# A change to a kernel

A Trainium2 kernel in raw Bass. Each change is traced through the code before it is run; then its result is given, and at the end why.

## The inputs

From the reference program:

~~~python
kernel_name = 'mk_gnn_resnorm_d4_gnn_r8_260f5a'
~~~

The reference program's inputs, by name, type and shape:

~~~text
x: float32 [1250, 512]
src: int32 [21250]
dst: int32 [21250]
edge_attr_4: float32 [21250, 4]
edge_attr_8: float32 [21250, 8]
L0_gnn_W_gat: float32 [512, 512]
L0_gnn_att_src: float32 [8, 64]
L0_gnn_att_dst: float32 [8, 64]
L0_gnn_gat_bias: float32 [512]
L0_gnn_bn_gamma: float32 [512]
L0_gnn_bn_beta: float32 [512]
L0_gnn_W_skip: float32 [512, 512]
L0_gnn_b_skip: float32 [512]
L1_gnn_W_up0: float32 [128, 128]
L1_gnn_W_up1: float32 [128, 128]
L1_gnn_W_mlp1: float32 [8, 64]
L1_gnn_W_mlp2: float32 [64, 64]
L1_gnn_W_mlp3: float32 [64, 64]
L1_gnn_W_mlp4: float32 [64, 512]
L1_gnn_W_out0: float32 [256, 128]
L1_gnn_W_out1: float32 [256, 128]
L2_gnn_W: float32 [512, 512]
L2_gnn_a: float32 [1024, 1]
L2_gnn_base_w: float32 [512, 512]
L2_gnn_spline_w: float32 [512, 512, 8]
L3_gnn_w: float32 [512, 1024]
~~~

## The kernel

This version passes the check below. Parts that the changes do not touch are left out, as marked.

~~~python
import numpy as np
import concourse.bass as bass
from concourse import mybir
from contextlib import ExitStack
N, D, E = 1250, 512, 21250
H, C = 8, 64
MUL, HID = 128, 64
NP, NB = 125, 10
KT = D // 128
EC = E // NP
GT = 4
GS = GT * 128
# ... lines 13 to 15 left out
R_DL, R_SRCF, R_SRCI, R_Y, R_F = 0, 1, 2, 4, 8
NEG = -1.0e30
# ... lines 18 to 50 left out
HB = NB // 2
# ... lines 52 to 55 left out
        self.eng, self.sem, self.n, self.i, self.per, self.at = eng, sem, 0, None, 0, 0
# ... lines 57 to 69 left out
        self.i, self.per, self.at = i, per, 0
# ... lines 71 to 73 left out
        self.i, self.at = None, 0
def build(nc, a, out):
# ... lines 76 to 83 left out
    with ctx:
# ... lines 85 to 88 left out
        def sem(name):
            return ctx.enter_context(nc.semaphore(name))
# ... lines 91 to 110 left out
        sel_r = sb("sel_r", [128, 2 * H])
# ... lines 112 to 115 left out
        ident = sb("ident", [128, 128])
        upper = sb("upper", [128, 128])
        ones = sb("ones", [128, 192])
# ... lines 119 to 122 left out
        epsc = sb("epsc", [128, 1])
# ... lines 124 to 136 left out
        def at(off, shape, dt=f32):
            size = int(np.prod(shape[1:]))
            words = size if dt in (f32, f32r, i32, u32) else (size + 1) // 2
            assert off + words <= ARENA
            v = arena[:shape[0], off:off + words]
            if dt != f32:
                v = v.bitcast(dt)
            if len(shape) == 3:
                v = v.rearrange("p (a b) -> p a b", a=shape[1])
            if len(shape) == 4:
                v = v.rearrange("p (a b c) -> p a b c", a=shape[1], b=shape[2])
            return v
        PS = ctx.enter_context(nc.psum_tensor("PS", [128, 8, 512], f32))
# ... lines 150 to 159 left out
        EMP = NT // 4
# ... lines 161 to 180 left out
        sc = sb("sc", [NP, NB, 2 * H])
# ... lines 182 to 184 left out
        uv = sb("uv", [NP, NB, 2 * H])
# ... lines 186 to 237 left out
        w_up0, w_up1 = at(25504, [128, MUL]), at(25632, [128, MUL])
        w_m4 = at(25952, [128, 4 * MUL])
        w_o0, w_o1 = at(26464, [128, 2, MUL]), at(26720, [128, 2, MUL])
        msgT = at(10240, [128, 8, NDB * DB])
        gidx = sb("gidx", [128, 2, TP], u32)
# ... lines 243 to 256 stand in the diff
        rden2 = at(21700, [128, N])
        Psum = at(25500, [NP, N])
        w_sp = at(12500, [128, 2, KT * D])
        basis_at = [at(o, [128, KT * HB * NP]) for o in (27000, 5000)]
# ... lines 261 to 291 left out
        s_cols_cp = sem("s_cols_cp")
# ... lines 293 to 325 left out
        s_l2_agg = sem("s_l2_agg")
        s_l2_cp = sem("s_l2_cp")
# ... lines 328 to 332 left out
        s_mt_cp = sem("s_mt_cp")
# ... lines 334 to 349 left out
        s_r4_ps = sem("s_r4_ps")
        s_psum_ok = sem("s_psum_ok")
# ... lines 352 to 367 left out
        s_skip_ps = sem("s_skip_ps")
        s_sort_ok = sem("s_sort_ok")
        s_lane_ok = sem("s_lane_ok")
        s_lane_cp = sem("s_lane_cp")
# ... lines 372 to 378 stand in the diff
        s_t_ok = sem("s_t_ok")
        s_tot_ok = sem("s_tot_ok")
        s_tpw_ps = sem("s_tpw_ps")
        s_uv2_in = sem("s_uv2_in")
# ... lines 383 to 398 left out
        s_r4_cp = sem("s_r4_cp")
# ... lines 400 to 410 left out
        s_y1_cp = sem("s_y1_cp")
# ... lines 412 to 453 left out
        mm_no = {key: k + 1 for k, key in enumerate(products_in_order())}
        silu_no = {key: k + 1 for k, key in enumerate(silus_in_order())}
        def hid3_of(m):
            return hid3_end if m >= NM - 2 else hid3
        def hid2(n):
            return hid2_of[n // 2 % 2][:, n % 2, :]
        def kview(w):
            return w.rearrange("(k p) n -> p k n", p=128)
# ... lines 462 to 467 stand in the diff
        def _(sp):
            sp.dma_start(dsti, a["dst"].rearrange("(p e) -> p e", p=NP)).then_inc(s_dst_in, 16)
            sp.dma_start(srci, a["src"].rearrange("(p e) -> p e", p=NP)).then_inc(s_rec_in, 16)
            sp.dma_start(a4, a["edge_attr_4"].rearrange("(p e) k -> p e k", p=NP)).then_inc(s_rec_in, 16)
# ... lines 472 to 474 left out
            for q, name in enumerate(("L0_gnn_att_src", "L0_gnn_att_dst")):
# ... lines 476 to 480 left out
            flat = recs.rearrange("(q p e) k -> q p (e k)", p=128, e=EMP)
            for q in range(NQ):
                sp.dma_start(flat[q], empty.rearrange("p e k -> p (e k)")).then_inc(s_recs_clear, 16)
# ... lines 484 to 491 left out
            for q, name in enumerate(("L0_gnn_gat_bias", "L0_gnn_bn_gamma", "L0_gnn_bn_beta")):
# ... lines 493 to 497 left out
            def load_row(h):
                sp.dma_start(as_b[:, h % 2, :], as_rows[h:h + 1, :].to_broadcast([NP, N])).then_inc(s_asb_in0, 16)
# ... lines 500 to 513 left out
            for q in range(2):
                sp.dma_start(UV[:, 1, q, :], uv_rows[1 + q * H:2 + q * H, :].to_broadcast([NP, N])).then_inc(s_uv_in1, 16)
            with sp.Fori(0, H // 2 - 1) as i:
                for par in range(2):
                    sp.wait_ge(s_uv_free, i * 2 + (par + 3))
                    for q in range(2):
                        sp.dma_start(UV[:, par, q, :], uv_rows[bass.ds(i * 2 + (par + 2 + q * H), 1), :].to_broadcast([NP, N]))\
# ... lines 521 to 556 left out
            sp.wait_ge(s_psum_ok, NB)
# ... lines 558 to 583 left out
        def _(pool):
            pool.memset(upper[:], 1.0)
            pool.memset(ident[:], 0.0)
            pool.memset(ones[:], 1.0)
            pool.memset(epsc[:], EPS)
# ... lines 589 to 594 left out
            pool.memset(wa2[:], 0.0)
# ... lines 596 to 609 left out
            pool.affine_select(out=ident[:], in_=ident[:], compare_op=ALU.not_equal, fill=1.0, base=0,
# ... lines 611 to 620 left out
            for h in range(HROWS + 2, H):
                pool.wait_ge(s_asb_free, h + 1)
                pool.nop(nofuse=True)
                pool.dma_start(as_b[:, h % 2, :], as_rows[h:h + 1, :].to_broadcast([NP, N]))\
# ... lines 625 to 656 left out
            pool.dma_start(rrow[0:C, :], rec_rows[H - 2:H - 1, :].to_broadcast([C, N])).then_inc(s_den_io, 16)
# ... lines 658 to 690 left out
        def _(pe):
# ... lines 692 to 699 left out
            t.matmul(PS[:, 1, 64:64 + NDB], ones[:NP, 0:128], tot_e[:], start=True, stop=True).then_inc(s_order_ps, 1)
            def count_order():
                pe.wait_ge(s_tot_ok, 2)
                t.matmul(PS[:NP, 0, 0:NBK], upper[:NP, :NP], tot, start=True, stop=True)
                t.matmul(PS[:, 0, 32:32 + NBK], ones[:NP, 0:128], tot, start=True, stop=True).then_inc(s_order_ps, 1)
# ... lines 705 to 727 left out
            def quad_rows(w, xt, q, bank, done):
                n0, n1 = q * 512, min(N, (q + 1) * 512)
                for k in range(KT):
                    ins = t.matmul(PS[32 * k:32 * k + 32, bank, 0:n1 - n0], w[:, k, :], xt[:, k, n0:n1], start=True, stop=True,
                                   tile_position=(0, 32 * k))
                ins.then_inc(done, 1)
            def row_part(q):
                if q == 2:
                    pe.wait_ge(s_r4_cp, 2)
                pe.wait_ge(s_r4_cp, q + 1)
                n0, n1 = q * 512, min(N, (q + 1) * 512)
                t.matmul(PS[:2 * H, 2 + q % 2, 0:n1 - n0], sel_r[:NP], rows4[:, n0:n1], start=True, stop=True).then_inc(s_rows_ps, 1)
# ... lines 740 to 767 left out
            t.matmul(PS[:NBK, 3, 8:9], gbase[0:1, :], ones[0:1, 0:1], start=True, stop=True).then_inc(s_gc_ps, 1)
            for j in range(ROUNDS):
# ... lines 770 to 777 left out
                if j == ROUNDS - 3:
                    pe.wait_ge(s_r4_cp, 1)
                    quad_rows(wa, xT, 2, 2, s_r4_ps)
                if j == ROUNDS - 2:
                    pe.wait_ge(s_r4_cp, 3)
# ... lines 783 to 817 left out
            for n in range(NPAIR):
# ... lines 819 to 825 left out
                if n == SKIP0:
                    pe.wait_ge(s_cols_cp, 1)
                if n >= SKIP0 and (n - SKIP0) % 2 == 0 and (n - SKIP0) // 2 < NB * (KT + 1):
                    skip_part((n - SKIP0) // 2 // (KT + 1), (n - SKIP0) // 2 % (KT + 1) - 1)
            def max_rows(h):
                if h >= 2:
                    pe.wait_ge(s_asb_free, h + 1)
                for q in range(3):
                    n0, n1 = q * 512, min(N, (q + 1) * 512)
# ... lines 835 to 916 left out
            pe.wait_ge(s_uv2_in, 6)
            pe.wait_ge(s_hid_ok, silu_no[3, NM - 1])
            uv_transposes(uv, 2 * H, s_uvt_ps, 5)
            pe.wait_ge(s_uvrow_ok, 1)
            pe.wait_ge(s_hs1_ok, 1)
            def den_columns():
                pe.wait_ge(s_head_free, H + 2)
                for b in range(NB):
                    ins = t.matmul(PS[:NP, 7, b:b + 1], drow[C:C + 1, b * NP:(b + 1) * NP], ones[C:C + 1, 0:1],
                                   start=True, stop=True, tile_position=(C, 0))
                ins.then_inc(s_den_ps, 1)
            def rec_rows():
                pe.wait_ge(s_rrow_ok, H // 2 + 1)
                for b in range(NB):
                    ins = t.matmul(PS[C:2 * C, b // 4, (b % 4) * NP:(b % 4 + 1) * NP],
                                   rcol[:, 1, b:b + 1].to_broadcast([NP, C]), ident[:NP, :NP], start=True, stop=True,
                                   tile_position=(0, C))
                ins.then_inc(s_den_ps, 1)
            def products_of_head(i, par):
                pe.wait_ge(s_hs_ok, i * 2 + (par + 1))
                pe.wait_ge(s_head_free, i * 2 + (par + 1))
                for sblk in range(NB):
                    pe.wait_ge(s_p_ok, i * (2 * NB) + (par * NB + sblk + 1))
                    for q in range(3):
                        n0, n1 = q * 512, min(N, (q + 1) * 512)
                        ins = t.matmul(PS[:, 3 * par + q, 0:n1 - n0], hs[:, sblk, par * C:par * C + 2 * C],
                                       wt[:, sblk % WR, n0:n1], start=(sblk == 0), stop=(sblk == NB - 1))
# ... lines 944 to 949 left out
            def back(b):
# ... lines 951 to 954 left out
                for k in range(KT):
                    ins = t.transpose(PS[:NP, 6 + b % 2, k * 128:(k + 1) * 128], OT[:, k, b * NP:(b + 1) * NP], ident[:])
                ins.then_inc(s_o_ps, 1)
            def x1_transposes(b):
# ... lines 959 to 961 left out
                for k in range(4):
                    src = x_sb[:, b, 0:MUL] if k == 0 else x_sb[:, b, MUL + k - 1:D:3]
                    ins = t.transpose(PS[:, 4 + b % 2, k * 128:k * 128 + NP], src, ident[:NP, :NP])
# ... lines 965 to 975 left out
            def w2_transposed(c):
                if c >= 1:
                    pe.wait_ge(s_wa_cp, KT + c + 1)
                for k in range(KT):
                    ins = t.transpose(PS[:, c % 2, k * 128:(k + 1) * 128], w_l2[:, k, c * 128:(c + 1) * 128], ident[:])
                ins.then_inc(s_wt_ps, 1)
            pe.wait_ge(s_gelu_ok, 1)
            for b in range(NB + 3):
                if b == 5:
                    pe.wait_ge(s_wl2_in, 32)
                    t.transpose(PS[:, 1, 0:2 * KT], a2r[:], ident[:2 * KT, :2 * KT]).then_inc(s_wt_ps, 1)
# ... lines 987 to 1002 left out
            def tpw(k, buf, n):
                pe.wait_ge(s_prod_ok, n + TP - 2)
                for q in range(2):
                    r = slice(q * HID, (q + 1) * HID)
                    t.matmul(PS[:, tpw_bank[(2 * k + q) % 4], :], h3[r, buf, k * 128:(k + 1) * 128], w_m4[r, :], start=True, stop=True,
                             tile_position=(q * HID, 0)).then_inc(s_tpw_ps, 1)
            def scat(m, n):
                pe.wait_ge(s_prod_ok, n + (TP + 1))
                pe.wait_ge(s_sel_ok, n + (2 * TP + 1))
                s, bank = m % 4, out_bank[m % 4]
                for v, quad, c0, c1, o0, start, stop in (
# ... lines 1014 to 1017 left out
                    w = (c1 - c0) * MUL
                    ins = t.matmul(PS[quad * DB:(quad + 1) * DB, bank, o0 * MUL:o0 * MUL + w], sel4[:, s, v * DB:(v + 1) * DB],
                                   prod[:, s, c0 * MUL:c1 * MUL], start=start, stop=stop, tile_position=(0, quad * DB))
# ... lines 1021 to 1039 left out
            def x2_transposes(b):
# ... lines 1041 to 1043 left out
                for k in range(KT):
                    ins = t.transpose(PS[:, 6 + b % 2, k * 128:k * 128 + NP], x_sb[:, b, k * 128:(k + 1) * 128], ident[:NP, :NP])
                ins.then_inc(s_xt_ps, 1)
            def msg_transposes(b):
                for h in range(2):
                    if b >= 2:
                        pe.wait_ge(s_mt_cp, 2 * (b - 2) + h + 1)
                    for k in range(4):
                        c0 = (4 * b + k) * 256 + h * 128
                        ins = t.transpose(PS[:, 2 * (b % 2) + h, k * 128:(k + 1) * 128], acc[:, c0:c0 + 128], ident[:])
                    ins.then_inc(s_mt_ps, 1)
            msg_transposes(0)
            for b in range(NB):
                if b + 1 < NB:
                    msg_transposes(b + 1)
                pe.wait_ge(s_mt_cp, 2 * (b + 1))
                if b == 0:
                    pe.wait_ge(s_wo_ok, 1)
                if b >= 2:
                    pe.wait_ge(s_y1_cp, b - 1)
                for q, pair in enumerate(((0, 7), (2, 4), (6, 1), (3, 5))):
                    for n, (c, w) in enumerate(zip(pair, (w_o0, w_o0) if q == 0 else (w_o1, w_o1))):
                        ins = t.matmul(PS[:NP, 4 + b % 2, q * MUL:(q + 1) * MUL], msgT[:, c, b * NP:(b + 1) * NP], w[:, n, :],
                                       start=(n == 0), stop=(n == 1))
# ... lines 1068 to 1130 stand in the diff
                                w[:, k * D:(k + 1) * D], start=(first and k == 0), stop=False, skip_group_check=True)
            def spline_step(half, i, par):
                slot = 1 - par
                pe.wait_ge(s_wsp_in0 if slot == 0 else s_wsp_in1, i * 16 + 16 * (4 * half + 1))
                pe.wait_ge(s_basis_ok, i * 2 + (NSPL * half + par + 1))
# ... lines 1136 to 1156 left out
            for i in range(NSPL // 2):
                for par in range(2):
                    spline_step(1, i, par)
                    if 2 * i + par == NSPL - 2:
                        pe.wait_ge(s_big_ok, 1)
                        t.matmul(PS[:NP, 0, 0:NB], upper[:NP, :NP], big[:], start=True, stop=True)
                        t.matmul(PS[:NP, 0, 16:16 + NB], ones[:NP, 0:NP], big[:], start=True, stop=True).then_inc(s_big_ps, 1)
            def x3_transposes(b):
# ... lines 1165 to 1167 left out
                for k in range(KT):
                    ins = t.transpose(PS[:, 1 + b % 2, k * 128:k * 128 + NP], x_sb[:, b, k * 128:(k + 1) * 128], ident[:NP, :NP])
# ... lines 1170 to 1173 left out
            for q in range(2):
                ins = t.matmul(PS[:, 0, 32 + q:33 + q], blist[:, q, :], ones[:NP, 0:1],
# ... lines 1176 to 1225 left out
        def _(act):
# ... lines 1227 to 1229 left out
            def ln_sqrt(layer, b):
                act.wait_ge(s_ln_var, (layer - 1) * NB + b + 1)
                A(rstd[:, b:b + 1], mv[:, b, 1:2], ACT.Sqrt, bias=epsc[:NP, :]).then_inc(s_ln_sd, 1)
            def evac_T(dst, done, copied, banks, n0, layer, then):
                if layer:
                    ln_sqrt(layer, 0)
                for b in range(NB):
                    if layer and b + 1 < NB:
                        ln_sqrt(layer, b + 1)
                    act.wait_ge(done, n0 + b + 1)
                    A(dst[:, :, b * NP:(b + 1) * NP],
                      PS[:, banks[b % 2], :].rearrange("p (k n) -> p k n", k=KT)[:, :, 0:NP], ACT.Copy).then_inc(copied, 1)
# ... lines 1242 to 1245 left out
            def evac_uv(dst, nr, b0, ok, done):
                act.wait_ge(done, 1)
                for q in range(3):
                    n0, n1 = q * 4 * NP, min(N, (q + 1) * 4 * NP)
                    ins = A(dst[:, n0:n1], PS[:nr, b0 + q, 0:n1 - n0], ACT.Copy)
                ins.then_inc(ok, 1)
            def scale_lanes(j):
# ... lines 1253 to 1255 left out
                for n in range(SB):
                    r, e, c = (j % SBUFS) * PR + n // 2, n % 2, j * SB + n
                    ins = A(lane_dl[:, r, :, e], lane_oh[:, r, :, e], ACT.Copy, scale=dl1[:, c:c + 1])
                ins.then_inc(s_lane_cp, 1)
            def gat_out(b):
                act.wait_ge(s_h_ps, b + 1)
                A(h_sb[:, b, :], PS[:NP, 6 + b % 2, :], ACT.Copy).then_inc(s_h_cp, 1)
            def w_transposed(c):
                act.wait_ge(s_wt_ps, c + 1)
                A(wgT[:, c, :], PS[:, 2 + c % 2, :], ACT.Copy).then_inc(s_wa_cp, 1)
            for b in range(NB):
                act.wait_ge(s_xt_ps, b + 1)
                A(xT[:, :, b * NP:(b + 1) * NP],
                  PS[:, 4 + b % 2, :].rearrange("p (k n) -> p k n", k=KT)[:, :, 0:NP], ACT.Copy).then_inc(s_xt_cp, 1)
# ... lines 1270 to 1275 left out
            A(wa[:, :, 0:2 * H], PS[:, 2, 0:KT * 2 * H].rearrange("p (k n) -> p k n", k=KT), ACT.Copy).then_inc(s_wa_cp, 1)
            for b in range(HB, NB - 2):
                gat_out(b)
            def quad_out(q, bank):
                n0, n1 = q * 512, min(N, (q + 1) * 512)
                act.wait_ge(s_r4_ps, q + 1)
                A(rows4[:, n0:n1], PS[:NP, bank, 0:n1 - n0], ACT.Copy).then_inc(s_r4_cp, 1)
            def rows_out(q):
                n0, n1 = q * 512, min(N, (q + 1) * 512)
                act.wait_ge(s_rows_ps, q + 1)
                A(rows16[:, n0:n1], PS[:2 * H, 2 + q % 2, 0:n1 - n0], ACT.Copy).then_inc(s_rows_cp, 1)
# ... lines 1287 to 1300 left out
            def counts_out(n):
# ... lines 1302 to 1305 left out
                A(cnt_ev[:, n % 3, :], psv, ACT.Copy).then_inc(s_cnt_left, 1)
            def skip_out(b):
                act.wait_ge(s_skip_ps, b + 1)
                A(x_sb[:, b, :], PS[:NP, 6 + b % 2, :], ACT.Copy).then_inc(s_skip_cp, 1)
            for n in range(NPAIR):
                counts_out(n)
                if n == 1:
                    act.wait_ge(s_cols_ps, 1)
                    A(sc[:].rearrange("p b n -> p (b n)"), PS[:NP, 6, 0:NB * 2 * H], ACT.Copy).then_inc(s_cols_cp, 1)
# ... lines 1315 to 1317 left out
            def cast_counts(b):
                if b >= 2:
                    act.wait_ge(s_cntt_ps, 3 * (b - 1))
                A(cnt_f[:, b % 2, :], cd[:, b, :], ACT.Copy).then_inc(s_cntf_ok, 1)
            act.wait_ge(s_cnt_flushed, NPAIR)
            cast_counts(0)
            for b in range(NB):
                if b + 1 < NB:
                    cast_counts(b + 1)
                for q in range(3):
                    u, j0, j1 = 3 * b + q, 4 * q, min(NB, 4 * q + 4)
                    act.wait_ge(s_cntt_ps, u + 1)
                    A(cnt_s[:, j0:j1, b * NP:(b + 1) * NP],
                      PS[:NP, 6 + u % 2, 0:(j1 - j0) * NP].rearrange("p (j n) -> p j n", n=NP), ACT.Copy).then_inc(s_cnts_cp, 1)
# ... lines 1332 to 1338 left out
            def feat_in(blk):
# ... lines 1340 to 1343 left out
                A(fT[:, blk % 2, 0:w], PS[:, 0, 0:w], ACT.Copy).then_inc(s_ft_cp, 1)
            def silu1(m):
                w, s = width(m // 2) * 128, 2 * m % 4
                act.wait_ge(s_mlp_ps, max(mm_no[1, 2 * m + 1], mm_no[2, 2 * m - 3] if m >= 2 else 0))
                A(hid1[:, s:s + 2, 0:w], PS[:, s:s + 2, 0:w], ACT.Silu, scale=sc0).then_inc(s_hid_ok, 1)
            def silu2(m):
                w = width(m // 2) * 128
                act.wait_ge(s_mlp_ps, max(mm_no[2, 2 * m + 1], mm_no[3, 2 * m - 3] if m >= 2 else 0))
                A(hid2_of[m % 2][:, :, 0:w], PS[:, 4:6, 0:w], ACT.Silu, scale=sc1).then_inc(s_hid_ok, 1)
            def silu3(m):
# ... lines 1354 to 1358 left out
                A(hid3_of(m)[:, s:s + 2, 0:w], PS[:, 6:8, 0:w], ACT.Silu, scale=sc1).then_inc(s_hid_ok, 1)
            def rows_in(dst, q, n):
                for c in range(3):
                    n0, n1 = c * 4 * NP, min(N, (c + 1) * 4 * NP)
                    act.wait_ge(s_uvt2_ps, n + 3 * q + c + 1)
                    A(dst[:, q, n0:n1], PS[:NP, 3 * q + c, 0:n1 - n0], ACT.Copy).then_inc(s_uv2_in, 1)
            def first_features(par):
                A(hs[:, :, par * 2 * C:par * 2 * C + C], h_sb.rearrange("p b (h c) -> p b h c", h=H)[:, :, par, :], ACT.Copy)\
# ... lines 1367 to 1384 left out
            A(expw[:], epsc[0:1, 0:1], ACT.Exp, scale=0.0)
            def evac_head(h, i, par, last=False):
# ... lines 1387 to 1391 left out
                ins = A(drow[num:num + 1, :], pv[den:den + 1, :], ACT.Copy)
                if last:
                    ins.then_inc(s_head_free, 1)
                A(OT[num:num + C, bass.ds(i, 1), :].rearrange("p a n -> p (a n)"), pv[num:num + C, :], ACT.Copy)\
                    .then_inc(s_head_free, 1)
            h5 = h_sb.rearrange("p b (h c) -> p b h c", h=H)
            def next_features(h, par):
                act.wait_ge(s_pv_done, h * NB + WR)
                c0 = (1 - par) * 2 * C
                A(hs[:, :, c0:c0 + C], h5[:, :, bass.ds(h + 1, 1), :].rearrange("p b h c -> p b (h c)"), ACT.Copy)\
                    .then_inc(s_hs_ok, 1)
            def act_head(h, par, before, fill):
                for sblk in range(NB):
                    act.wait_ge(s_t_ok, h * NB + (sblk + 1))
                    A(wt[:, sblk % WR, :], wt[:, sblk % WR, :], ACT.Exp, bias=c2[:, par, sblk:sblk + 1]).then_inc(s_e_ok, 1)
# ... lines 1407 to 1422 left out
            def gelu(k, n0):
                o_k = OT[:, k, n0:n0 + N // 2]
                return A(o_k, o_k, ACT.Gelu, scale=scl1[:, k:k + 1], bias=shf1[:, k:k + 1])
            for part, ks in enumerate((range(KT - 1), range(KT - 1, KT))):
                k0, k1 = ks[0], ks[-1] + 1
                act.wait_ge(s_var_ok, part + 1)
                A(scl1[:, k0:k1], mv1[:, k0:k1, 1], ACT.Sqrt, bias=epsc[:, :]).then_inc(s_bnsd_ok, 1)
# ... lines 1430 to 1436 left out
            def xup_out(b):
# ... lines 1438 to 1440 left out
                A(xup_st[:, b % 2, :], PS[:NP, 2 + b % 2, :], ACT.Copy, scale=float(MUL) ** -0.5).then_inc(s_xup_cp, 1)
                if b == 3:
                    act.wait_ge(s_wt_ps, KT + 2)
                    A(a2[:].rearrange("p q t -> p (q t)"), PS[:, 1, 0:2 * KT], ACT.Copy).then_inc(s_wa_cp, 1)
                if 4 <= b < 4 + KT:
                    act.wait_ge(s_wt_ps, KT + (b - 4) + 3)
                    A(w2T[:, b - 4, :], PS[:, b % 2, :], ACT.Copy).then_inc(s_wa_cp, 1)
            evac_T(xT1, s_xt_ps, s_xt_cp, (4, 5), NB, 1, xup_out)
            act.wait_ge(s_wt_ps, 2 * KT + 3)
            A(wa2[:, :, 0:2], PS[:, 5, 0:KT * 2].rearrange("p (k n) -> p k n", k=KT), ACT.Copy).then_inc(s_wa_cp, 1)
            act.wait_ge(s_w1_in, 16 * 6)
            A(w_o0[:, 1, :], w_o0[:, 1, :], ACT.Copy, scale=3.0 ** -0.5).then_inc(s_wo_ok, 1)
            def scaled_onehots(m, par, n, n4, group):
# ... lines 1454 to 1456 left out
                if m % 4 == 0:
# ... lines 1458 to 1463 left out
                    A(eq4[:, m // 4, :], eq4[:, m // 4, :], ACT.Relu, scale=-1.0, bias=1.0).then_inc(s_eq_ok, 1)
                    act.wait_ge(s_eq_ok, n4 + n4)
                act.wait_ge(s_scat_done, n + 1)
                for y in range(4):
                    ins = A(sel4[:, s, y * DB:(y + 1) * DB], eq4[:, m // 4, s * DB:(s + 1) * DB], ACT.Copy,
                            scale=gslot[:, par, c + R_Y + y:c + R_Y + y + 1])
# ... lines 1470 to 1474 left out
            def x2_in(b):
                act.wait_ge(s_xt_ps, 2 * NB + b + 1)
                A(xT2[:, :, b * NP:(b + 1) * NP],
                  PS[:, 6 + b % 2, :].rearrange("p (k n) -> p k n", k=KT)[:, :, 0:NP], ACT.Copy).then_inc(s_xt_cp, 1)
            m5 = msgT.rearrange("p (h j) (b n) -> p h j b n", h=2, n=DB)
            def msg_in(b):
                for h in range(2):
# ... lines 1482 to 1487 stand in the diff
                    ln_sqrt(2, b - 1)
# ... lines 1489 to 1529 stand in the diff
                av = aggT[:, :, half * HW:(half + 1) * HW]
                if half == 0:
                    act.wait_ge(s_aggT_ok, KT - 1)
                    A(as3(silu_at[0])[:, 0:KT - 1, :], av[:, 0:KT - 1, :], ACT.Silu).then_inc(s_silu_ok, 1)
# ... lines 1534 to 1538 left out
                with act.Fori(0, NSPL // 2) as i:
                    for par in range(2):
                        act.wait_ge(s_cslot_ok, i * 2 + (8 * half + par + 1))
                        A(as3(sv), av, ACT.Abs, scale=KAPPA / STEP, bias=cslot[:, par:par + 1]).then_inc(s_sv_ok, 1)
# ... lines 1543 to 1546 left out
            def z_out(b):
                act.wait_ge(s_z_ps, b + 1)
                A(z_hi[:NP, b, :], PS[:NP, ZB[b % len(ZB)], :], ACT.Copy).then_inc(s_z_cp, 1)
            def kept_counts(k):
                A(cnt50[:NP, k, :], cnt_s[:, k, :], ACT.Copy, scale=keep[:, k:k + 1]).then_inc(s_p3_ok, 1)
# ... lines 1552 to 1554 left out
            def x3_in(b):
                act.wait_ge(s_xt_ps, 3 * NB + b + 1)
                A(xT3[:, :, b * NP:(b + 1) * NP],
                  PS[:, 1 + b % 2, :].rearrange("p (k n) -> p k n", k=KT)[:, :, 0:NP], ACT.Copy).then_inc(s_xt_cp, 1)
# ... lines 1559 to 1579 left out
            A(big_z[:], big_zrow, ACT.Copy).then_inc(s_z_cp, 1)
# ... lines 1581 to 1583 left out
        def _(dve):
# ... lines 1585 to 1614 left out
            link(v.tensor_tensor_scan(gend_e[:], ones[:, :NDB], ngf_e[:], 0.0, ALU.mult, ALU.add))
# ... lines 1616 to 1620 left out
            link(v.tensor_copy(pair_e[:], base_e[:].unsqueeze(2).to_broadcast([NP, NDB, 2])))
# ... lines 1622 to 1624 left out
            link(v.tensor_tensor(as_pairs(val_s), as_pairs(cum_e), pair_e[:].unsqueeze(2).to_broadcast([NP, NDB, EC // 2, 2]),
# ... lines 1626 to 1628 left out
            while m > 1:
                hf = m // 2
                link(v.tensor_tensor(val_e[:, 0:hf, :], val_e[:, 0:hf, :], val_e[:, m - hf:m, :], ALU.add))
                m -= hf
# ... lines 1633 to 1658 left out
            link(v.tensor_tensor_scan(gend, ones[:, :NBK], ngf, 0.0, ALU.mult, ALU.add))
# ... lines 1660 to 1664 left out
            link(v.tensor_copy(pair_k[:], base.unsqueeze(2).to_broadcast([NP, NBK, 2])))
            val_s = val_k.bitcast(i16)
            link(v.tensor_tensor(as_pairs(val_s), as_pairs(cum_k), pair_k[:].unsqueeze(2).to_broadcast([NP, NBK, EC // 2, 2]), ALU.add))
            link(v.tensor_tensor(val_s, val_s, mask_k, ALU.mult))
            m = NBK
            while m > 1:
                hf = m // 2
                link(v.tensor_tensor(val_k[:, 0:hf, :], val_k[:, 0:hf, :], val_k[:, m - hf:m, :], ALU.add))
                m -= hf
# ... lines 1674 to 1678 left out
            v.tensor_reduce(sel_r[:], ident[:].rearrange("p (k r) -> p r k", k=KT)[:, 0:2 * H, :], X, ALU.add)
            dve.wait_ge(s_recs_clear, 16 * NQ)
            for j in range(ROUNDS):
                if j >= SBUFS:
                    dve.wait_ge(s_order_ps, 3 + j - SBUFS)
                rs = slice((j % SBUFS) * PR, (j % SBUFS + 1) * PR)
                def of_pairs(vals, width):
                    return vals[:, j * SB:(j + 1) * SB].rearrange("p (a t) -> p a t", t=2).unsqueeze(2)\
                        .to_broadcast([NP, PR, width, 2])
                def numbers(width):
                    return iota2[:NP, 0:2 * width].rearrange("p (c t) -> p c t", t=2).unsqueeze(1).to_broadcast([NP, PR, width, 2])
# ... lines 1690 to 1718 left out
            def dst_onehots(w):
                if w >= 2:
                    dve.wait_ge(s_cnt_ps, WP * (w - 1))
                v.tensor_tensor(oh_dst[:, w % 2 * WP:(w % 2 + 1) * WP],
                                iota2[:, 0:2 * NP].rearrange("p (c t) -> p c t", t=2).unsqueeze(1).to_broadcast([128, WP, NP, 2]),
                                srt_d[:, 2 * WP * w:2 * WP * (w + 1)].rearrange("p (a t) -> p a t", t=2).unsqueeze(2)
                                .to_broadcast([128, WP, NP, 2]), ALU.is_equal).then_inc(s_oha_ok, 1)
# ... lines 1726 to 1794 left out
            dve.wait_ge(s_uv2_in, 6)
# ... lines 1796 to 1891 left out
            def layernorm(layer, add, had=0):
                n0 = (layer - 1) * NB
                for b in range(NB + 1):
# ... lines 1895 to 1897 left out
                    if b >= 1:
                        dve.wait_ge(s_ln_sd, n0 + b)
# ... lines 1900 to 1902 left out
                dve.wait_ge(s_x_ok, n0 + NB)
# ... lines 1904 to 1909 left out
            for b in range(NB):
                d = cnt_s[:, b, b * NP:(b + 1) * NP]
                ins = v.tensor_tensor(d, d, ident[:NP, :NP], ALU.subtract)
# ... lines 1913 to 1924 left out
            def scalar_products(j):
# ... lines 1926 to 1930 left out
                v.tensor_tensor(pr[:, :, :, 0, :], w[:, :, :, 0, :], xg[:, :, 0:1, :].to_broadcast([128, 2, 2, MUL]), ALU.mult)
            def vector_products(j):
                xg, w, pr = of_pair(j)
                v.tensor_tensor(pr[:, :, :, 1:4, :], w[:, :, :, 1, :].unsqueeze(3).to_broadcast([128, 2, 2, 3, MUL]),
                                xg[:, :, 1:4, :].unsqueeze(2).to_broadcast([128, 2, 2, 3, MUL]), ALU.mult).then_inc(s_prod_ok, 2)
# ... lines 1936 to 1958 left out
            def add2(b):
                dve.wait_ge(s_y1_ps, b + 1)
                v.scalar_tensor_tensor(x_sb[:, b, 0:MUL], PS[:NP, 4 + b % 2, 0:MUL], oscale, x_sb[:, b, 0:MUL], ALU.mult, ALU.add)
                xv = x_sb[:, b, MUL:D].rearrange("p (u m) -> p m u", m=3)
                v.scalar_tensor_tensor(xv, PS[:NP, 4 + b % 2, MUL:D].rearrange("p (m u) -> p m u", m=3), oscale, xv,
                                       ALU.mult, ALU.add).then_inc(s_y1_cp, 1)
# ... lines 1965 to 1978 stand in the diff
                    dve.wait_ge(s_cols_cp, 2)
                link(v.tensor_tensor(mt2[:, bs], mx1[:, bs], sc[:, bs, 0], ALU.add))
                link(v.scalar_tensor_tensor(mt2[:, bs], mt2[:, bs], SLOPE, mt2[:, bs], ALU.mult, ALU.max))
                v.tensor_tensor(uv[:, bs, 0], sc[:, bs, 0], mt2[:, bs], ALU.subtract)
                link(v.scalar_tensor_tensor(uv[:, bs, 1], sc[:, bs, 0], SLOPE, mt2[:, bs], ALU.mult, ALU.subtract))
                dve.sem_inc(s_uv2_ok, 1)
# ... lines 1985 to 2020 stand in the diff
                                rden2[:, cols], ALU.mult).then_inc(s_aggT_ok, 1)
            dve.wait_ge(s_aggT_ok, KT + 1)
            def basis_step(half, i, par):
                slot = 1 - par
                v.tensor_copy(cslot[:, par:par + 1], cen[:, bass.ds(i * 2 + par, 1)]).then_inc(s_cslot_ok, 1)
# ... lines 2026 to 2046 left out
            for i in range(NSPL // 2):
                for par in range(2):
                    basis_step(1, i, par)
                    n = 2 * i + par
                    if 1 <= n <= HB:
                        ks = slice(2 * (n - 1), 2 * n)
# ... lines 2053 to 2067 left out
            def list_big():
# ... lines 2069 to 2071 left out
                link(v.tensor_tensor_scan(bend[:], ones[:NP, :NB], btot[:], 0.0, ALU.mult, ALU.add))
                link(v.tensor_tensor(bslot[:], bend[:], btot[:], ALU.subtract))
                link(v.tensor_tensor(bslot[:], bslot[:], PS[:NP, 0, 0:NB], ALU.add))
                link(v.tensor_tensor(bsel[:], bslot[:].unsqueeze(2).to_broadcast([NP, NB, MAXBIG]),
                                     iota_dst[:NP, 0:MAXBIG].unsqueeze(1).to_broadcast([NP, NB, MAXBIG]), ALU.is_equal))
                link(v.tensor_tensor(bsel[:], bsel[:], big[:].unsqueeze(2).to_broadcast([NP, NB, MAXBIG]), ALU.mult))
                link(v.tensor_tensor(bnode[:], bsel[:], node_no[:].unsqueeze(2).to_broadcast([NP, NB, MAXBIG]), ALU.mult))
                v.tensor_reduce(bred[:, 0, :], bnode[:].rearrange("p k r -> p r k"), X, ALU.add)
                link(v.tensor_reduce(bred[:, 1, :], bsel[:].rearrange("p k r -> p r k"), X, ALU.add))
                v.tensor_copy(blist[:].rearrange("p q (g r) -> p q g r", g=4)[:, :, :, 0:MAXBIG],
                              bred[:].unsqueeze(2).to_broadcast([NP, 2, 4, MAXBIG])).then_inc(s_big_ok, 1)
            def index_big():
                dve.wait_ge(s_big_ps, 2)
                v.tensor_copy(bidx_c[:], PS[:, 0, 32:33])
                for g in range(4):
                    r = slice(32 * g, 32 * g + 32)
# ... lines 2088 to 2150 left out
~~~

## The check

Each version is built for the chip and then run in the instruction-level simulator with its race detector on. The run must end, and the outputs must be finite and agree with the reference within bounds. A version can fail by a data race, a semaphore race, a deadlock, NaN or inf, wrong values, a read of memory that it has not written, or a refusal by the build. The simulator fills memory that was never written with NaN and refuses most reads of bytes that still belong to an earlier tile.

## Change 1, to the kernel above

~~~diff
--- before.py
+++ after.py
@@ -243,14 +243,13 @@
         gslot = sb("gslot", [128, 2, TP * RW])
         P50 = at(0, [NP, NB, N])
         UV2 = at(12500, [NP, 2, N])
-        t2, e2 = at(15000, [NP, 2, HB * NP]), at(23000, [NP, 2, HB * NP])
+        t2, e2 = at(27100, [NP, 2, HB * NP]), at(23000, [NP, 2, HB * NP])
         wa2 = sb("wa2", [128, KT, 32])
         rows4b = at(0, [128, N])
         w_l2, w2T = at(26976, [128, KT, D]), at(20600, [128, KT, D])
         expw = sb("expw", [1, 1])
         a2r, a2 = sb("a2r", [2 * KT, 128]), sb("a2", [128, 2, KT])
         xT2 = at(20480, [128, KT, N])
-        st_b = at(10800, [NP, N])
         nomask2 = at(12100, [NP, NB, N], bf16)
         junk2 = at(18800, [NP, 2, N], bf16)
         aggT = at(16600, [128, KT, N])
@@ -372,7 +371,6 @@
         s_wt_ps = sem("s_wt_ps")
         s_sp_free = sem("s_sp_free")
         s_sq2_ok = sem("s_sq2_ok")
-        s_st_ok = sem("s_st_ok")
         s_st_ps = sem("s_st_ps")
         s_sv_ok = sem("s_sv_ok")
         s_t2_ok = sem("s_t2_ok")
@@ -462,6 +460,10 @@
         DEN_IO = 96 * (H // 2 - 1)
         def y2_bank(half, b):
             return (b + 6 + 5 * half) % 8
+        def pieces(f):
+            o0, o1 = f * HB * NP, (f + 1) * HB * NP
+            cut = o1 // 512 * 512
+            return ((o0, cut), (cut, o1)) if o0 < cut < o1 else ((o0, o1),)
         def bass_row(v, p):
             return v.rearrange("(a n) -> a n", a=1).to_broadcast([p, v.shape[0]])
         @block.sync
@@ -1068,63 +1070,68 @@
                 ins.then_inc(s_y1_ps, 1)
                 if b >= 2:
                     x2_transposes(b - 2)
+            def score_row(q):
+                n0, n1 = q * 512, min(N, (q + 1) * 512)
+                pe.wait_ge(s_r4_cp, 4 + q)
+                t.matmul(PS[:NP, q, 0:n1 - n0], sel_r[:, 1:2].to_broadcast([128, NP]), rows4b[:, n0:n1], start=True, stop=True)\
+                    .then_inc(s_st_ps, 1)
+            pe.wait_ge(s_mt_cp, 2 * NB)
+            quad_rows(wa2, xT2, 0, 3, s_r4_ps)
             for b in range(NB - 2, NB):
                 x2_transposes(b)
+            score_row(0)
+            pe.wait_ge(s_y1_cp, NB)
             pe.wait_ge(s_xt_cp, 3 * NB - 1)
-            quad_rows(wa2, xT2, 0, 0, s_r4_ps)
-            quad_rows(wa2, xT2, 1, 1, s_r4_ps)
+            quad_rows(wa2, xT2, 1, 4, s_r4_ps)
             pe.wait_ge(s_xt_cp, 3 * NB)
-            quad_rows(wa2, xT2, 2, 2, s_r4_ps)
-            for q in range(3):
-                n0, n1 = q * 512, min(N, (q + 1) * 512)
-                pe.wait_ge(s_r4_cp, 4 + q)
-                t.matmul(PS[:NP, 3 + q, 0:n1 - n0], sel_r[:, 1:2].to_broadcast([128, NP]), rows4b[:, n0:n1], start=True, stop=True)\
-                    .then_inc(s_st_ps, 1)
+            quad_rows(wa2, xT2, 2, 5, s_r4_ps)
+            score_row(1)
+            score_row(2)
             for b in range(NB):
-                ins = t.matmul(PS[:NP, 6, b * 2:(b + 1) * 2], rows4b[:, b * NP:(b + 1) * NP], sel_r[:, 0:2], start=True, stop=True)
+                ins = t.matmul(PS[:NP, 3, b * 2:(b + 1) * 2], rows4b[:, b * NP:(b + 1) * NP], sel_r[:, 0:2], start=True, stop=True)
             ins.then_inc(s_cols_ps, 1)
             def half_rows(hf):
                 pe.wait_ge(s_uv2_ok, hf + 1)
                 for q in range(2):
                     for j in range(HB):
-                        ins = t.matmul(PS[:NP, 4 * hf + 2 * q + j // 4, (j % 4) * NP:(j % 4 + 1) * NP],
-                                       uv[:, hf * HB + j, q:q + 1].to_broadcast([NP, NP]), ident[:NP, :NP], start=True, stop=True)
+                        ins = t.transpose(PS[:NP, 4 * (1 - hf) + 2 * q + j // 4, (j % 4) * NP:(j % 4 + 1) * NP],
+                                          uv[:, hf * HB + j, q:q + 1].to_broadcast([NP, NP]), ident[:NP, :NP])
                         if j >= 3:
                             ins.then_inc(s_uvt2_ps, 1)
-            pe.wait_ge(s_st_ok, 3)
-            half_rows(0)
-            half_rows(1)
-            def agg_part(w, b0, k, c0=0, c1=N):
-                for q in range(-(-(c1 - c0) // 512)):
-                    n0, n1 = c0 + q * 512, min(c1, c0 + (q + 1) * 512)
-                    ins = t.matmul(PS[:, b0 + q, 0:n1 - n0], w, P50[:, k, n0:n1], start=(k == 0), stop=(k == NB - 1))
-                return ins
             def x_feat(k, f):
                 return x_sb[:, k, f * 128:(f + 1) * 128]
+            def half_part(hf, k, f):
+                for o0, o1 in pieces(f):
+                    c0 = hf * HB * NP + o0 - f * HB * NP
+                    ins = t.matmul(PS[:, 4 * (1 - hf) + o0 // 512, o0 % 512:o0 % 512 + o1 - o0], x_feat(k, f), P50[:, k, c0:c0 + o1 - o0],
+                                   start=(k == 0), stop=(k == NB - 1), skip_group_check=True)
+                if k == NB - 1:
+                    ins.then_inc(s_l2_agg, 1)
+            def column_sums():
+                pe.wait_ge(s_l2_cp, 6)
+                pe.wait_ge(s_psum_ok, NB - 1)
+                for q in range(3):
+                    n0, n1 = q * 512, min(N, (q + 1) * 512)
+                    ins = t.matmul(PS[:, q, 0:n1 - n0], ones[:NP, 0:128], Psum[:, n0:n1], start=True, stop=True)
+                ins.then_inc(s_l2_agg, 1)
+            half_rows(0)
             for hf in range(2):
                 pe.wait_ge(s_uv2_in, 6 + 4 * (hf + 1))
                 for k in range(NB):
                     pe.wait_ge(s_p2_ok, hf * NB + k + 1)
-                    for f in range(2):
-                        ins = agg_part(x_feat(k, f), 4 * hf + 2 * f, k, hf * HB * NP, (hf + 1) * HB * NP)
-                        if k == NB - 1:
-                            ins.then_inc(s_l2_agg, 1)
-            def column_sums():
-                pe.wait_ge(s_l2_cp, 4)
-                pe.wait_ge(s_psum_ok, NB - 1)
-                for q in range(3):
+                    for f in range(KT - 1):
+                        half_part(hf, k, f)
+                    if hf == 0 and k == NB - 3:
+                        half_rows(1)
+            pe.wait_ge(s_l2_cp, 3)
+            for k in range(NB):
+                if k == 2:
+                    column_sums()
+                for q in (1, 2, 0):
                     n0, n1 = q * 512, min(N, (q + 1) * 512)
-                    ins = t.matmul(PS[:, 5 + q, 0:n1 - n0], ones[:NP, 0:128], Psum[:, n0:n1], start=True, stop=True)
-                ins.then_inc(s_l2_agg, 1)
-            pe.wait_ge(s_l2_cp, 2)
-            for k in range(NB):
-                ins = agg_part(x_feat(k, 2), 0, k)
-                if k == 6:
-                    column_sums()
-            ins.then_inc(s_l2_agg, 1)
-            pe.wait_ge(s_psum_ok, NB)
-            for k in range(NB):
-                ins = agg_part(x_feat(k, 3), 3, k)
+                    if k == 0 and q == 0:
+                        pe.wait_ge(s_l2_cp, 6)
+                    ins = t.matmul(PS[:, 3 + q, 0:n1 - n0], x_feat(k, KT - 1), P50[:, k, n0:n1], start=(k == 0), stop=(k == NB - 1))
             ins.then_inc(s_l2_agg, 1)
             def spline_product(half, b, k, lhs, w, first):
                 return t.matmul(PS[:NP, y2_bank(half, b), :], lhs[:, (k * HB + b) * NP:(k * HB + b + 1) * NP],
@@ -1482,6 +1489,10 @@
                     act.wait_ge(s_mt_ps, 2 * b + h + 1)
                     A(m5[:, h, :, 4 * b:4 * b + 4, :].rearrange("p j b n -> p b j n"),
                       PS[:, 2 * (b % 2) + h, :].rearrange("p (b j n) -> p b j n", b=4, n=DB), ACT.Copy).then_inc(s_mt_cp, 1)
+            def score_parts(q, bank):
+                n0, n1 = q * 512, min(N, (q + 1) * 512)
+                act.wait_ge(s_r4_ps, 4 + q)
+                A(rows4b[:, n0:n1], PS[:, bank, 0:n1 - n0], ACT.Copy).then_inc(s_r4_cp, 1)
             for b in range(NB):
                 msg_in(b)
                 if b >= 1:
@@ -1489,41 +1500,35 @@
                 if b >= 3:
                     x2_in(b - 3)
             ln_sqrt(2, NB - 1)
-            for b in range(NB - 3, NB):
-                x2_in(b)
-            for q in range(3):
-                n0, n1 = q * 512, min(N, (q + 1) * 512)
-                act.wait_ge(s_r4_ps, 4 + q)
-                A(rows4b[:, n0:n1], PS[:, q, 0:n1 - n0], ACT.Copy).then_inc(s_r4_cp, 1)
-            for q in range(3):
-                n0, n1 = q * 512, min(N, (q + 1) * 512)
-                act.wait_ge(s_st_ps, q + 1)
-                A(st_b[:, n0:n1], PS[:NP, 3 + q, 0:n1 - n0], ACT.Copy).then_inc(s_st_ok, 1)
+            x2_in(NB - 3)
+            score_parts(0, 3)
+            x2_in(NB - 2)
+            x2_in(NB - 1)
+            score_parts(1, 4)
+            score_parts(2, 5)
             act.wait_ge(s_cols_ps, 2)
-            A(sc[:, :, 0:2], PS[:NP, 6, 0:NB * 2].rearrange("p (b n) -> p b n", n=2), ACT.Copy).then_inc(s_cols_cp, 1)
+            A(sc[:, :, 0:2], PS[:NP, 3, 0:NB * 2].rearrange("p (b n) -> p b n", n=2), ACT.Copy).then_inc(s_cols_cp, 1)
+            A(expw[:], epsc[0:1, 0:1], ACT.Exp, scale=0.0)
             HW = HB * NP
             def half_rows(hf):
                 for q in range(2):
                     for c in range(2):
                         n0, n1 = hf * HW + c * 4 * NP, hf * HW + min(HB, 4 * (c + 1)) * NP
                         act.wait_ge(s_uvt2_ps, 6 + 4 * hf + 2 * q + c + 1)
-                        A(UV2[:, q, n0:n1], PS[:NP, 4 * hf + 2 * q + c, 0:n1 - n0], ACT.Copy).then_inc(s_uv2_in, 1)
+                        A(UV2[:, q, n0:n1], PS[:NP, 4 * (1 - hf) + 2 * q + c, 0:n1 - n0], ACT.Copy).then_inc(s_uv2_in, 1)
             half_rows(0)
             for u in range(2 * NB):
                 act.wait_ge(s_t2_ok, u + 1)
                 if u >= 2:
                     act.wait_ge(s_p2_ok, u - 1)
                 A(e2[:, u % 2, :], t2[:, u % 2, :], ACT.Exp, bias=c2[:, 0, u % NB:u % NB + 1]).then_inc(s_e2_ok, 1)
-                if u == 2:
+                if u == NB - 1:
                     half_rows(1)
             for hf in range(2):
-                for f in range(2):
-                    b0 = 4 * hf + 2 * f
-                    act.wait_ge(s_l2_agg, 2 * hf + f + 1)
-                    A(aggT[:, f, hf * HW:(hf + 1) * HW], PS[:, b0:b0 + 2, :].rearrange("p a n -> p (a n)")[:, 0:HW], ACT.Copy)\
-                        .then_inc(s_l2_cp, 1)
-            act.wait_ge(s_l2_agg, 6)
-            A(aggT[:, 2, :], PS[:, 0:3, :].rearrange("p a n -> p (a n)")[:, 0:N], ACT.Copy).then_inc(s_l2_cp, 1)
+                for f in range(KT - 1):
+                    act.wait_ge(s_l2_agg, (KT - 1) * hf + f + 1)
+                    flat = PS[:, 4 * (1 - hf):4 * (1 - hf) + 4, :].rearrange("p a n -> p (a n)")
+                    A(aggT[:, f, hf * HW:(hf + 1) * HW], flat[:, f * HW:(f + 1) * HW], ACT.Copy).then_inc(s_l2_cp, 1)
             def as3(v):
                 return v.rearrange("p (k n) -> p k n", k=KT)
             for half in range(2):
@@ -1965,14 +1970,15 @@
                 dve.wait_ge(s_y1_cp, b + 1)
             layernorm(2, add2)
             link(v.tensor_scalar(nomask2, cnt_s[:], 0.0, NEG, ALU.is_equal, ALU.mult))
-            dve.wait_ge(s_st_ok, 3)
+            dve.wait_ge(s_st_ps, 3)
+            scores = PS[:NP, 0:3, :].rearrange("p a n -> p (a n)")[:, 0:N]
             HW = HB * NP
             mt2 = at(27000, [NP, NB])
             def half_terms(hf):
                 bs = slice(hf * HB, (hf + 1) * HB)
                 for b in range(hf * HB, (hf + 1) * HB):
                     (link if b % HB in (0, HB - 1) else ch.trail)(
-                         v.tensor_tensor_reduce(out=junk2[:, b % 2, :], in0=nomask2[:, b, :], in1=st_b, scale=1.0, scalar=NEG,
+                         v.tensor_tensor_reduce(out=junk2[:, b % 2, :], in0=nomask2[:, b, :], in1=scores, scale=1.0, scalar=NEG,
                                                 op0=ALU.add, op1=ALU.max, accum_out=mx1[:, b:b + 1]))
                 link(v.scalar_tensor_tensor(mx1[:, bs], mx1[:, bs], 0.5 * NEG, mx1[:, bs], ALU.is_gt, ALU.mult))
                 if hf == 0:
@@ -1985,36 +1991,41 @@
             half_terms(0)
             v.tensor_scalar(c8[:, 0, :], sc[:, :, 1], 1.0 - SLOPE, None, ALU.mult)
             link(v.tensor_scalar(c2[:, 0, :], sc[:, :, 1], SLOPE, None, ALU.mult))
-            half_terms(1)
             dve.sem_inc(s_sp_free, 1)
             def add_tile(j):
                 dve.wait_ge(s_p2_ok, NB + j + 1)
                 if j >= 2:
                     dve.wait_ge(s_psum_ok, j - 1)
                 v.tensor_tensor(Psum, P50[:, 0, :] if j == 1 else Psum, P50[:, j, :], ALU.add).then_inc(s_psum_ok, 1)
-            for u in range(2 * NB + 1):
-                if u % NB == 0 and u < 2 * NB:
-                    dve.wait_ge(s_uv2_in, 10 + 4 * (u // NB))
-                if u < 2 * NB:
+            def half_tiles(hf):
+                for u in range(hf * NB, (hf + 1) * NB + 1):
+                    if u % NB == 0 and u == hf * NB:
+                        dve.wait_ge(s_uv2_in, 10 + 4 * hf)
+                    half_step(u, hf)
+            def half_step(u, hf):
+                if u < (hf + 1) * NB:
                     cols = slice(u // NB * HW, (u // NB + 1) * HW)
                     t_tile(t2[:, u % 2, :], UV2[:, 0, cols], UV2[:, 1, cols], c8[:, 0, u % NB:u % NB + 1], s_t2_ok)
-                if u >= 1:
-                    k, cols = (u - 1) % NB, slice((u - 1) // NB * HW, ((u - 1) // NB + 1) * HW)
+                if u > hf * NB:
+                    k, cols = (u - 1) % NB, slice(hf * HW, (hf + 1) * HW)
                     dve.wait_ge(s_e2_ok, u)
                     p_tile(P50[:, k, cols], e2[:, (u - 1) % 2, :], cd[:, k, cols], s_p2_ok)
+            half_tiles(0)
+            half_terms(1)
+            half_tiles(1)
             for j in range(1, NB):
                 add_tile(j)
             link(v.tensor_reduce(deg[:], cd, X, ALU.add))
             link(v.tensor_scalar(cen[:], cen[:], -KAPPA, KAPPA * (1.0 + 1.0 / STEP), ALU.mult, ALU.add))
-            dve.wait_ge(s_l2_agg, 5)
-            ins = v.tensor_scalar(rden2, PS[:, 5:8, :].rearrange("p a n -> p (a n)")[:, 0:N], 0.5, None, ALU.max)
+            dve.wait_ge(s_l2_agg, 7)
+            ins = v.tensor_scalar(rden2, PS[:, 0:3, :].rearrange("p a n -> p (a n)")[:, 0:N], 0.5, None, ALU.max)
             ins.then_inc(s_psum_ok, 1)
             dve.wait_ge(s_psum_ok, NB)
             link(v.reciprocal(rden2, rden2))
             for f in range(KT - 1):
-                dve.wait_ge(s_l2_cp, f + 3)
+                dve.wait_ge(s_l2_cp, f + KT)
                 v.tensor_tensor(aggT[:, f, :], aggT[:, f, :], rden2, ALU.mult).then_inc(s_aggT_ok, 1)
-            dve.wait_ge(s_l2_agg, 7)
+            dve.wait_ge(s_l2_agg, 8)
             for half in range(2):
                 cols = slice(half * HB * NP, (half + 1) * HB * NP)
                 v.tensor_tensor(aggT[:, KT - 1, cols], PS[:, 3:6, :].rearrange("p a n -> p (a n)")[:, cols],
~~~

### Trace

1. The hunks in order.
 - Layout: `t2` moves from 15000 to 27100; `st_b` and `s_st_ok` go.
 - `pieces(f)` is new and cuts a 625-column run at multiples of 512.
 - PE scores: `quad_rows` of `wa2` uses banks 3, 4, 5; `score_row(q)` uses banks 0 to 2; the column scores use bank 3.
 - PE half rows: `t.transpose` into banks 4 to 7 (half 0) and 0 to 3 (half 1).
 - PE aggregation: `half_part` puts three features in four banks; `column_sums` uses banks 0 to 2; the last feature uses banks 3 to 5.
 - ACT: `score_parts`, an early `Exp`, `half_rows(1)` after `u == NB - 1`, and `aggT` evacuated per half for three features.
 - DVE: scores are read from PSUM, `half_terms(1)` comes between the two tile halves, and the final waits use new values of `s_l2_agg` and `s_l2_cp`.

2. Does the new layout overwrite live data? `t2` takes 2*625 = 1250 words, 27100 to 28350, while `mt2` takes 27000 to 27010. The existing `basis_at[0]` spans 27000 to 29500, so the arena is large enough. `nomask2` spans 12100 to 18350. Blocks 5 to 9, still needed by the later `half_terms(1)`, begin at 12100 + 5*625 = 15225. `UV2` ends at 15000, so the first half's tile writes do not touch them. `aggT` at 16600 does overlap them, but ACT reaches its evacuation only after `u = 19`, which needs `t2_ok` 20 and therefore a finished `half_terms(1)`. The layout closes.

3. Are the score banks free? `pe.wait_ge(s_mt_cp, 2 * NB)` releases banks 0 to 3 before bank 3 is written. `score_row(0)` waits for `s_r4_cp` 4; three increments belong to the earlier rows, so 4 means `score_parts(0, 3)` has landed. `pe.wait_ge(s_y1_cp, NB)` releases banks 4 and 5. Quad 1 needs columns to 1024, and 3*NB-1 covers nine blocks, or 1125 columns. The column-score matmuls in bank 3 follow the wait for `s_r4_cp` 4. Some waits inside `x2_transposes` are left out. DVE waits for `s_st_ps` 3, and each `tensor_tensor_reduce` has one PSUM input, which the Trainium skill's PSUM page permits.

4. Is there a cycle over the halves? Half 0: DVE increments `s_uv2_ok`, PE writes banks 4 to 7, ACT raises `s_uv2_in` from 6 to 10, and DVE runs u = 0 to 10 in `half_tiles(0)`. Its last trip waits for `s_e2_ok` 10, which ACT gives at u = 9 before entering `half_rows(1)`. DVE then runs `half_terms(1)`. PE, after k = 7, waits for `s_uv2_ok` 2 and then writes banks 0 to 3. ACT takes `s_uv2_in` to 14, which DVE awaits at u = 10. No cycle. The `t2` slot at u = 11 was read by ACT at u = 9, covered by the wait for `s_e2_ok` 10. The transposes of broadcast columns give the same row copies as the removed matmuls.

5. Which columns does `half_part` use? With HB*NP = 625:
 - f = 0: (0,512), (512,625), so bank 0 whole and bank 1 columns 0 to 113.
 - f = 1: (625,1024), (1024,1250), so bank 1 columns 113 to 512 and bank 2 columns 0 to 226.
 - f = 2: (1250,1536), (1536,1875), so bank 2 columns 226 to 512 and bank 3 columns 0 to 339.

 The addresses are disjoint and no piece crosses a bank. For half 0 the banks are these plus 4.

6. Can these groups be open together? Every piece carries `start=(k == 0)`, with f inside the k loop. By hand for half 0, bank 5:
 - k = 0, f = 0: start True, columns 0 to 113 written, their bits set.
 - k = 0, f = 1: start True, columns 113 to 512. The Trainium skill's PSUM page states that the first matmul's flag clears the written bits of the whole 2 KiB bank over the quadrants written. All 128 output partitions are written, so the bits of columns 0 to 113 are cleared.
 - k = 1, f = 0: start False on columns 0 to 113 with clear bits, so the product overwrites the k = 0 sum.
 - k = 2 to 9: bits set, products add.

 The final value is the sum over k = 1 to 9. Source block 0 is lost for f = 0, destinations 512 to 624 of the half. In bank 6 the start of f = 2 clears f = 1 in the same way, losing block 0 for f = 1, destinations 399 to 624. Bank 7 has one group and is right. Half 1 repeats this in banks 1 and 2.

7. Does anything restore the bits or the lost product? `skip_group_check=True` alters no flag sent to the engine. The transposes in those banks come earlier. The evacuation copies `flat[:, f * HW:(f + 1) * HW]` as it stands, and `column_sums` still sums all ten blocks of P into the denominator. The numerator therefore lacks block 0's weighted features while the denominator keeps its weight. The result stays finite. Block 0 holds 125 of 1250 sources, so a tenth of the terms is missing on average, in 113 columns of one feature tile and 226 of another per half. The self term is missing too wherever a destination lies in block 0 and in those columns; half 0, f = 0 destinations 512 to 624 lie in block 4, so there it is only neighbours. The error enters `aggT` and the spline layer.

8. Is the evacuation ordered against its bank neighbours? ACT reads f = 0 of half 1 from banks 0 and 1 on `s_l2_agg` 4. PE's next matmuls, f = 1 at k = 9, write bank 1 columns 113 to 512, and no wait separates them. The bytes are disjoint but bank and quadrants are shared, which the PSUM page calls a collision if simultaneous. Half 0 has the same missing edge in bank 5. This is a second fault, dependent on overlap in time and on detection by bank rather than by bytes.

9. Do the tail waits hold? `s_l2_agg` reaches 6 after both halves, 7 after `column_sums` at k = 2, and 8 at the end. Banks 4 and 5 are released by `s_l2_cp` 3 and bank 3 by 6. `column_sums` needs nine `s_psum_ok`, given by DVE's `add_tile` 1 to 9. DVE reads banks 0 to 2 after 7 and banks 3 to 5 after 8. The last feature has one group per bank, so its sums are right.

10. The cleared bits strike on every schedule, already at k = 1 of the first half. The bank overlap in step 8 appears later and depends on timing; it is the main alternative. The forecast is finite outputs outside the bounds.

Verdict before the run: it gives wrong values (chance of passing: 9 in 100).

### Result

The version failed with a data race.

~~~text
PsumBankConflict: PSUM bank conflict (core 0): Activation READ(PS) and the earlier PE WRITE(PS) both use PSUM bank 5, partitions 0-31, and nothing orders them: the earlier instruction is PE instruction #3866 and engine Activation is only synchronized with PE instructions through #3865.
Prior Instruction I-4053 :  PE Matmult out=[dt.float32@PS_set+2673:[[4096, 128], [1, 399]]] in=[dt.float32@arena_set+11250:[[29550, 125], [1, 399]], dt.float32@x_sb_set+4736:[[5120, 125], [1, 128]]] start_tensor_calc=False stop_tensor_calc=True tile_size=(128, 128) tile_position=(0, 0) 
Current Instruction I-6326 : ACT Activation wait:S[s_l2_agg]>=1 out=[dt.float32@arena_set+16600:[[29550, 128], [1, 625]]] in=[dt.float32@PS_set+2048:[[4096, 128], [1, 625]], 0, 1, 0] func=ActivationFunctionType.Copy  update:S[s_l2_cp]++1
~~~

## Why change 1 failed

Another version passed the same check. Against the failing version (the hunks that bear on the fault; one other is left out):

~~~diff
--- before.py
+++ after.py
@@ -1104,8 +1104,8 @@
                 for o0, o1 in pieces(f):
                     c0 = hf * HB * NP + o0 - f * HB * NP
                     ins = t.matmul(PS[:, 4 * (1 - hf) + o0 // 512, o0 % 512:o0 % 512 + o1 - o0], x_feat(k, f), P50[:, k, c0:c0 + o1 - o0],
-                                   start=(k == 0), stop=(k == NB - 1), skip_group_check=True)
-                if k == NB - 1:
+                                   start=(k == 0 and o0 % 512 == 0), stop=(k == NB - 1), skip_group_check=True)
+                if k == NB - 1 and f == KT - 2:
                     ins.then_inc(s_l2_agg, 1)
             def column_sums():
                 pe.wait_ge(s_l2_cp, 6)
@@ -1525,8 +1524,8 @@
                 if u == NB - 1:
                     half_rows(1)
             for hf in range(2):
+                act.wait_ge(s_l2_agg, hf + 1)
                 for f in range(KT - 1):
-                    act.wait_ge(s_l2_agg, (KT - 1) * hf + f + 1)
                     flat = PS[:, 4 * (1 - hf):4 * (1 - hf) + 4, :].rearrange("p a n -> p (a n)")
                     A(aggT[:, f, hf * HW:(hf + 1) * HW], flat[:, f * HW:(f + 1) * HW], ACT.Copy).then_inc(s_l2_cp, 1)
             def as3(v):
@@ -2017,7 +2016,7 @@
                 add_tile(j)
             link(v.tensor_reduce(deg[:], cd, X, ALU.add))
             link(v.tensor_scalar(cen[:], cen[:], -KAPPA, KAPPA * (1.0 + 1.0 / STEP), ALU.mult, ALU.add))
-            dve.wait_ge(s_l2_agg, 7)
+            dve.wait_ge(s_l2_agg, 3)
             ins = v.tensor_scalar(rden2, PS[:, 0:3, :].rearrange("p a n -> p (a n)")[:, 0:N], 0.5, None, ALU.max)
             ins.then_inc(s_psum_ok, 1)
             dve.wait_ge(s_psum_ok, NB)
@@ -2025,7 +2024,7 @@
             for f in range(KT - 1):
                 dve.wait_ge(s_l2_cp, f + KT)
                 v.tensor_tensor(aggT[:, f, :], aggT[:, f, :], rden2, ALU.mult).then_inc(s_aggT_ok, 1)
-            dve.wait_ge(s_l2_agg, 8)
+            dve.wait_ge(s_l2_agg, 4)
             for half in range(2):
                 cols = slice(half * HB * NP, (half + 1) * HB * NP)
                 v.tensor_tensor(aggT[:, KT - 1, cols], PS[:, 3:6, :].rearrange("p a n -> p (a n)")[:, cols],
~~~

The message names the pair. The ACT read starts at 2048, 625 wide: bank 4 and columns 0 to 112 of bank 5, which is `f = 0` of half 0. The PE write starts at 2673 = 5*512 + 113, 399 wide, with stop set: the first piece of `f = 1` at `k = 9`. ACT waits for `s_l2_agg` 1, raised by the last `f = 0` piece (likely #3865), so #3866 is unordered with the read. The bytes are disjoint but the bank and partitions are shared. The message names bank 5 and partitions 0-31; the Trainium skill's PSUM page likewise counts per bank and 32-partition quadrant, not per byte.

The cure is `if k == NB - 1 and f == KT - 2:` with one `act.wait_ge(s_l2_agg, hf + 1)` before the feature loop. No copy of a half starts before that half's last matmul completes, and PE matmuls complete in order. The DVE waits of 3 and 4 only follow the new count.

`start=(k == 0 and o0 % 512 == 0)` cures a second fault, the cleared written bits. Its matmuls of half 0 stand before #3866 in PE's order, but the run failed on the race, so no outputs were compared.

On a chip nothing orders the pair either. The PSUM page gives PSUM_COLLISION and wrong reads where the accesses overlap in time; whether they would overlap here was not run. The cleared bits would give wrong sums regardless.

The trace in hindsight. Step 8 reached the missing edge, even "Half 0 has the same missing edge in bank 5", but called it "dependent on overlap in time", and step 10 ranked it behind the cleared bits. That assumed a race is reported only when accesses meet. The check runs a race detector, which asks for an order. `act.wait_ge(s_l2_agg, (KT - 1) * hf + f + 1)` against the `f = 1` matmul behind the increment has none on any schedule. Wrong outputs are compared only after the run ends, so the race comes first. Step 8 also left out the second pair in each half: the copy of `f = 1` reads bank 6 (or 2) while `f = 2` writes it.

Step 6 is sound by the PSUM page, though not run. The passing version has neither fault: bank-aligned pieces alone clear the bits, and one increment ends each half. Step 7's remark on a missing self term is empty: the affected destinations, 399 to 624 within a half, never lie in block 0.

To carry over. When accumulation groups that are open together are packed so that two share a PSUM bank and quadrant, check that an evacuation of one waits for the last matmul of every group in its banks, or that those matmuls wait for the evacuation, and that no group there but the first carries the start flag. Rank an unordered same-bank pair ahead of wrong values when a race detector is on.
